# A change to a kernel

A Trainium2 kernel in raw Bass. Each change is traced through the code before it is run; then its result is given, and at the end why.

## The kernel

This version passes the check below. Parts that the changes do not touch are left out, as marked.

~~~python
import concourse.bass as bass
from concourse import mybir
from contextlib import ExitStack
F32 = mybir.dt.float32
F32R = mybir.dt.float32r
I32 = mybir.dt.int32
BF16 = mybir.dt.bfloat16
F16 = mybir.dt.float16
ALU = mybir.AluOpType
ACT = mybir.ActivationFunctionType
AX = mybir.AxisListType.X
P = 128
D = 16
# ... lines 14 to 35 stand in the diff
          edge_emb, w_ih, w_hh, b_ih, b_hh, out):
    NODES, EDGES = x.shape[0], src.shape[0]
    RELS, BASES = w_comp.shape
    TYPES = edge_emb.shape[0]
    CHUNKS = -(-EDGES // (P * CHUNK))
    CHUNKS += CHUNKS % 2
    COLS = CHUNKS * CHUNK
    LAST = EDGES - (P - 1) * COLS
    FULL = LAST // CHUNK // 2 * 2
    ROWS = P * COLS
    TILES = -(-NODES // P)
    TAIL = NODES - (TILES - 1) * P
    GROUP = 7
    GROUPS = TILES // GROUP
    REST = 112
    RD = D + 1
    RW = RELS * RD
    BANKS = 3
    BW = RW // BANKS
    PICK = CHUNKS + 1
    PICK_AT = P
    PICKS = TILES // 2
    assert TILES % 4 == 2 and 2 * RW <= 2 * CHUNK * 2 * D
    assert TILES % GROUP == 0 and GROUPS % 2 == 0 and CHUNK % 2 == 0 and RW % BANKS == 0 and BW <= 512
    assert 0 < LAST <= COLS and TILES <= P
    PAIRS = CHUNKS // 2
    SUM_BANKS = 7
    SUM_TILES = TILES // SUM_BANKS
    assert TILES % SUM_BANKS == 0 and SUM_TILES * 2 * D <= 512 and TILES * 2 * D <= COLS
    BLOCKS = 5
    BLOCK_TILES = -(-TILES // BLOCKS)
    BLOCK_W = BLOCK_TILES * D
    PADDED = BLOCKS * BLOCK_TILES
    STACKS = 4
    STACK_TILES = PADDED // STACKS
    FIFTH, FIFTH_BITS = 205, 10
# ... lines 72 to 78 stand in the diff
    OWN_RUNS = TILES - STATE_RUNS - CAT_RUNS - SUM0_RUNS - 2 * SUM1_RUNS
    STRIP = 32
    assert TYPES <= STRIP
    LEFT_PARTS = (0, 0, 0, 1, 1, 1, 2, 2)
    RIGHT_PARTS = (0, 1, 2, 0, 1, 2, 0, 1)
    assert len(LEFT_PARTS) * D == P
    ctx = ExitStack()
    with ctx:
        def sb(name, shape, dt=F32):
            return ctx.enter_context(nc.sbuf_tensor(name, shape, dt))
        def ps(name, shape, dt=F32):
            return ctx.enter_context(nc.psum_tensor(name, shape, dt))
        def sem(name):
            return ctx.enter_context(nc.semaphore(name))
        def sems(name):
            return [sem(f"{name}_{h}") for h in range(2)]
        relation_dram = nc.dram_tensor("relation_mats", (D * RELS, D), F32).ap()
        table0 = nc.dram_tensor("relation_table", (TILES * P * RELS, RD), F32).ap()
        table1 = nc.dram_tensor("type_table", (TILES * P * TYPES, D), F32).ap()
# ... lines 98 to 101 left out
        node_halves = sb("node_halves", [P, 2, BLOCKS, D, BLOCK_TILES], F32R)
# ... lines 103 to 106 left out
        types_sb = sb("types_sb", [P, COLS + 2 * CHUNK], I32)
        dst_sb = sb("dst_sb", [P, COLS + 1], I32)
        dst_before = sb("dst_before", [P, 1], I32)
        dst_after = sb("dst_after", [P, 1], I32)
        whole = sb("whole", [P, COLS])
        ident = sb("ident", [P, P])
        ident_bf = sb("ident_bf", [P, P], BF16)
        ones = sb("ones", [P, P])
        iota_i = sb("iota_i", [P, 2 * P], I32)
        run_start = sb("run_start", [P, 1], I32)
        zero_row = sb("zero_row", [1, 2 * D])
        wcT = sb("wcT", [BASES, RELS])
        basis = sb("basis", [BASES, D * D])
        mats = sb("mats", [RELS, D * D])
        Ws_sb = sb("Ws_sb", [D, D])
        WaT = sb("WaT", [D, 3])
        WaB = sb("WaB", [D, 3, P])
        rel_stack = sb("rel_stack", [P, RW], BF16)
        he_w = sb("he_w", [P, D])
# ... lines 126 to 140 stand in the diff
        parts_size = 3 * PADDED * D // 2
        work = sb("work", [P, max(work_at[-1], parts_size)])
        hot_tile, source, src_dot = [work[:, work_at[k]:work_at[k + 1]] for k in range(3)]
        hot_tile = hot_tile.rearrange("p (h c j) -> p h c j", h=2, c=SHARE)
        source = source.rearrange("p (c f) -> p c f", f=D)
        src_dot = src_dot.rearrange("p (c f) -> p c f", f=D)
        node_parts = work[:, 0:parts_size].bitcast(BF16).rearrange(
            "p (k g f j) -> p k g f j", k=3, g=STACKS, f=D)
        dst_w = sb("dst_w", [P, D])
        dst_score = sb("dst_score", [P, TILES])
        type_w = sb("type_w", [D, TYPES, D])
        gate_w = sb("gate_w", [2 * D + 2, 4 * D])
        xT = sb("xT", [P, 2, P], BF16)
        t0_buf = sb("t0_buf", [P, 2, RW])
        t0_flat = t0_buf[:, :, :].rearrange("p h c -> p (h c)")
        pick_size, in_size = QUAD * D * BLOCK_TILES, QUAD * D * D
        assert pick_size + in_size <= 2 * RW
        picked = t0_flat[:, 0:pick_size].rearrange("p (t f j) -> p t f j", t=QUAD, f=D)
        by_in = t0_flat[:, pick_size:pick_size + in_size].rearrange("p (t o i) -> p t o i", t=QUAD, o=D)
# ... lines 160 to 165 left out
        rows1 = rows0[:, :, :, 0:D]
# ... lines 167 to 194 left out
        has = edge_hi
        node_id = sb("node_id", [P, TILES], I32)
        node_f = sb("node_f", [P, TILES])
        first = sb("first", [P, 4])
# ... lines 199 to 215 left out
        t1_buf = t0_buf[:, :, 0:GROUP * TYPES * D]
# ... lines 217 to 219 left out
        ps_banks = ps("ps_table", [P, 2 * BANKS, 512])
        ps_table = [ps_banks[:, h * BANKS:(h + 1) * BANKS, :] for h in range(2)]
        assert QUAD + QUAD * D * D // 512 == 2 * BANKS
        by_type = ps_banks[:, QUAD:2 * BANKS, :].rearrange("p b e -> p (b e)").rearrange(
            "p (t o i) -> p t o i", t=QUAD, i=D)
# ... lines 225 to 229 left out
        assert 2 * CHUNK <= PICK_AT
# ... lines 231 to 268 left out
        match_step = sems("match_step")
        keys_set, match_ps, match_sb, match_set = sems("keys_set"), sems("match_ps"), sems("match_sb"), sems("match_set")
        types_in = sem("types_in")
        score_step, rows_scored = sem("score_step"), sem("rows_scored")
        looked_up = sems("looked_up")
        picked_set = sems("picked_set")
        products_ps, products_used, rows_made = sems("products_ps"), sems("products_used"), sems("rows_made")
# ... lines 276 to 297 left out
        table1_v = table1.rearrange("(t p r) f -> p t (r f)", p=P, r=TYPES)
# ... lines 299 to 302 left out
        match_bank = ps_misc[:, :].bitcast(F16).rearrange("p (k e) -> p k e", k=2)
        sum_banks = [ps_table[h][:, b, :] for h in range(2) for b in range(BANKS)] + [ps_misc[:, :]]
        pick_bank = ps_hist[:, PICK_AT:PICK_AT + 2 * P // 2].rearrange("p (t k) -> p t k", t=2)
        def runs_view(rows, count):
            return rows.bitcast(I32)[:, 0:count * CHUNK].rearrange("p (t c) -> p t c", c=CHUNK)
        run_parts = [
            (own_runs[:, 0:OWN_RUNS // 2, :], 0),
            (own_runs[:, OWN_RUNS // 2:OWN_RUNS, :], OWN_RUNS // 2),
            (runs_view(state[:, :, :].rearrange("p t f -> p (t f)"), STATE_RUNS), OWN_RUNS),
            (runs_view(cat[:, :, :, :].rearrange("p h t f -> p (h t f)"), CAT_RUNS), OWN_RUNS + STATE_RUNS),
            (runs_view(sums0[:, :, :, :].rearrange("p h t f -> p (h t f)"), SUM0_RUNS),
             OWN_RUNS + STATE_RUNS + CAT_RUNS),
            (runs_view(sums1[:, :, :, :].rearrange("p h t f -> p (h t f)"), SUM1_RUNS),
             OWN_RUNS + STATE_RUNS + CAT_RUNS + SUM0_RUNS),
            (runs_view(out_buf[:, :, :, :].rearrange("p h t f -> p (h t f)"), SUM1_RUNS),
             OWN_RUNS + STATE_RUNS + CAT_RUNS + SUM0_RUNS + SUM1_RUNS),
        ]
        def out_of_order(eng):
            eng.wait_ge(order_flag, 1)
            return eng.If(eng.value_load(disorder[0:1, 0:1], min_val=0, max_val=1))
        WEIGHTS_IN, X_IN, EDGES_IN, LATE_IN, HE_IN = 4 * 16, 2 * 16, 12 * 16, 13 * 16, 16
        SUMS_IN = 16 * GROUP
# ... lines 325 to 331 stand in the diff
            with nc.allow_non_contiguous_dma(reason="small weights, transposed once"):
                sp.dma_start(wcT[:, :], w_comp.rearrange("r b -> b r")).then_inc(weights_in, 16)
                sp.dma_start(basis[:, :].rearrange("b (i o) -> b i o", o=D),
                             weight.rearrange("b i o -> (b i o)").rearrange("(i b o) -> b i o", i=D, b=BASES)
                             ).then_inc(weights_in, 16)
                sp.dma_start(Ws_sb[:, :], Ws).then_inc(weights_in, 16)
                sp.dma_start(WaT[:, :], Wa.rearrange("a (k o) -> o (a k)", o=D)).then_inc(weights_in, 16)
                sp.dma_start(x_sb[:, 0:TILES - 1, :],
                             x[0:(TILES - 1) * P, :].rearrange("(t p) f -> p t f", p=P)).then_inc(x_in, 16)
                sp.wait_ge(pads_set, 1)
                sp.dma_start(x_sb[0:TAIL, TILES - 1, :], x[(TILES - 1) * P:NODES, :]).then_inc(x_in, 16)
                sp.wait_ge(mats_sb, 1)
                sp.dma_start(relation_dram.rearrange("(i r) o -> r i o", r=RELS),
                             mats[:, :].rearrange("r (i o) -> r i o", o=D)).then_inc(mats_out, 16)
                sp.wait_ge(mats_out, 16)
                sp.dma_start(rel_w[:, :, 0:D], relation_dram.rearrange("(r i) o -> i r o", i=D)).then_inc(rel_in, 16)
                sp.dma_start(rel_rows[:, :, :], relation_dram.rearrange("(r i) o -> r i o", i=D)).then_inc(rel_in, 16)
# ... lines 349 to 354 left out
            def store_tile(t, k):
                sp.wait_ge(t0_sb, t + 1)
                sp.dma_start(table0_v[:, bass.ds(t, 1), :], t0_tiles[k].unsqueeze(1)).then_inc(t0_out[k], 16)
# ... lines 358 to 362 left out
            with nc.allow_non_contiguous_dma(reason="small weights, transposed once"):
                for k in range(2):
                    sp.dma_start(emb_sb[k * STRIP:k * STRIP + TYPES, :], edge_emb).then_inc(late_in, 16)
                sp.dma_start(type_w[:, :, :], edge_emb.rearrange("t (m h) -> h t m", h=D)).then_inc(late_in, 16)
                for w, row, own in ((w_ih, 0, 2 * D), (w_hh, D, 3 * D)):
                    sp.dma_start(gate_w[row:row + D, 0:2 * D], w[0:2 * D, :].rearrange("g i -> i g")
                                 ).then_inc(late_in, 16)
                    sp.dma_start(gate_w[row:row + D, own:own + D], w[2 * D:3 * D, :].rearrange("g i -> i g")
                                 ).then_inc(late_in, 16)
                for b, row, own in ((b_ih, 2 * D, 2 * D), (b_hh, 2 * D + 1, 3 * D)):
                    b = b.rearrange("(a g) -> a g", a=1)
                    sp.dma_start(gate_w[row:row + 1, 0:2 * D], b[:, 0:2 * D]).then_inc(late_in, 16)
                    sp.dma_start(gate_w[row:row + 1, own:own + D], b[:, 2 * D:3 * D]).then_inc(late_in, 16)
# ... lines 376 to 384 left out
            for n in range(FULL, CHUNKS):
# ... lines 386 to 389 left out
                at = min(n * CHUNK, LAST - left)
                sp.wait_ge(he_tail, 16 * (n - FULL + 1))
                sp.dma_start(he[P - 1:P, h, 0:left, :], he_last[:, at:at + left, :]).then_inc(he_in[h], 16)
            def sum_edges(layer, scan, width):
                rows = scan[0:ROWS, :].rearrange("(p c) f -> p c f", c=COLS)
                def load(c):
                    wait_past(sp, spread_set, c + layer * COLS)
                    sp.dma_start(edge_row[:, 0:width].unsqueeze(1), rows[:, bass.ds(c, 1), :]).then_inc(edge_in, 16)
# ... lines 398 to 408 left out
            sp.dma_start(types_sb[0:REST, 0:COLS], body[0:REST, :]).then_inc(types_in, 16)
            sp.dma_start(types_sb[REST:P - 1, 0:COLS], body[REST:P - 1, :]).then_inc(types_in, 16)
            sp.dma_start(types_sb[P - 1:P, 0:LAST], last).then_inc(types_in, 16)
# ... lines 412 to 436 left out
        def _(pool):
# ... lines 438 to 441 left out
            pool.iota(less_key[:, :], pattern=[[-P, BLOCKS]], base=0, channel_multiplier=-1,
# ... lines 443 to 451 left out
            def gather(rows, table, index, width, landed, before=lambda k: None):
                pool.sem_inc(gather_begun, 1)
                for k in range(width):
                    before(k)
                    pool.indirect_dma_start(out=rows[:, k, :], out_offset=None, in_=table,
                                            in_offset=bass.IndirectOffsetOnAxis(ap=index[:, k:k + 1], axis=0)
                                            ).then_inc(landed, 16)
            def beside_look_ups(lay, m):
                def wait(k):
                    if k == 0 or lay.columns_before(k) > lay.columns_before(k - 1):
                        pool.wait_ge(looked_up[lay.n], m * lay.share + lay.columns_before(k))
# ... lines 463 to 465 left out
            for rows, first_tile in run_parts:
                for k in range(rows.shape[1]):
                    t = first_tile + k
                    pool.wait_ge(run_row_set, t // 2 + 1)
                    pool.indirect_dma_start(out=rows[:, k, :], out_offset=None, in_=dst_rows,
                                            in_offset=bass.IndirectOffsetOnAxis(ap=run_row[:, t:t + 1], axis=0)
                                            ).then_inc(runs_in, 16)
            def add_carries(layer, scan, scan_out, width):
# ... lines 474 to 476 left out
                pool.indirect_dma_start(out=scan, out_offset=bass.IndirectOffsetOnAxis(ap=fix_row[:, 0:1], axis=0),
                                        in_=carry[:, 0:width], in_offset=None, compute_op=ALU.add
# ... lines 479 to 481 left out
            def pair(i):
                for h in range(2):
# ... lines 484 to 487 left out
                    gather(rows0[:, h, :, :], table0, idx[:, h, :], layers[0].own, rows0_in[h],
# ... lines 489 to 503 left out
            def pair(i):
                for h in range(2):
                    pool.wait_ge(idx1_set[h], i + 1)
                    wait_past(pool, scan1_set[h], i)
                    for half in range(2):
                        pool.wait_ge(t1_out[half], 16 * (GROUPS // 2))
                    gather(rows1[:, h, :, :], table1, idx[:, h, :], layers[1].own, rows1_in[h],
# ... lines 511 to 525 left out
        def _(pe):
# ... lines 527 to 554 left out
                    for b in range(BANKS):
                        last = pe.matmul(ps_table[h][:, b, 0:BW], xT[:, h, :], rel_stack[:, b * BW:(b + 1) * BW],
                                         start=True, stop=True)
                    last.then_inc(t0_ps, 1)
            pair(0)
            with pe.Fori(1, TILES // 2) as i:
                pair(i)
            pe.wait_ge(order_set, 1)
            pe.wait_ge(xT_sb, TILES + 1)
            pe.matmul(ps_misc[:, 3 * P:3 * P + 1], ones[:, :], ordered[:, 0:1], start=True, stop=True
                      ).then_inc(order_ps, 1)
            pe.wait_ge(flags_set, 1)
            for k in range(2):
                last = pe.matmul(ps_misc[0:2 * D, k * P:(k + 1) * P], flag_cols[:, k, :], ident[:, :],
                                 start=True, stop=True)
            last.then_inc(flags_ps, 1)
            def spread_quad(lay, m, parity, q):
# ... lines 572 to 579 stand in the diff
            def look_up(lay, m, parity, q, duo):
                pe.wait_ge(match_set[lay.n], lay.quads_done(m, q))
                if isinstance(m, int) and m == 0 and q == 0:
                    pe.wait_ge(product_mats_set[lay.n], 1)
# ... lines 584 to 607 stand in the diff
                for q in range(lay.quads):
                    if q < lay.quads - 1:
                        spread_quad(lay, m, parity, q + 1)
                    elif not last:
                        spread_quad(lay, m + 1, 1 - parity, 0)
                    for duo in range(QUAD // DUO):
                        look_up(lay, m, parity, q, duo)
                    products(lay, m, parity, q)
            spread_quad(layers[0], 0, 0, 0)
            chunk_by_products(layers[0], 0, 0, False)
            def pair(i, last=False):
                for h in range(2):
                    if not (last and h == 1):
                        chunk_by_products(layers[0], i * 2 + (h + 1), (h + 1) % 2, last)
            pair(0)
            with pe.Fori(1, PAIRS - 1) as i:
                pair(i)
# ... lines 625 to 631 left out
            def sum_edges(layer, width):
                def add(c):
# ... lines 634 to 639 left out
                with out_of_order(pe):
                    add(0)
                    with pe.Fori(1, COLS - 1) as c:
                        add(c)
                    add(COLS - 1)
            sum_edges(0, 2 * D)
            spread_quad(layers[1], 0, 0, 0)
            def turn(h, lo, hi):
                for k in range(GROUP):
                    bank = ps_misc if k < 4 else ps_hist
                    last = pe.transpose(bank[0:hi - lo, (k % 4) * P:(k % 4 + 1) * P],
                                        cat[:, h, k, lo:hi], ident[:, :])
# ... lines 652 to 691 left out
        def _(act):
            with nc.allow_non_contiguous_dma(reason="one column"):
                act.wait_ge(pads_set, 1)
                act.wait_ge(rel_in, 32)
                for a, to, at in ((src, src_sb, 0), (type_90, types_sb, 0), (dst, dst_sb, 1)):
                    body, last = edge_views(a)
                    act.dma_start(to[0:REST, at:at + COLS], body[0:REST, :]).then_inc(edges_in, 16)
                    act.dma_start(to[REST:P - 1, at:at + COLS], body[REST:P - 1, :]).then_inc(edges_in, 16)
                    act.dma_start(to[P - 1:P, at:at + LAST], last).then_inc(edges_in, 16)
                dst_body, dst_last = edge_views(dst)
                act.dma_start(dst_before[1:P, :], dst_body[:, COLS - 1:COLS]).then_inc(edges_in, 16)
                act.dma_start(dst_after[0:P - 2, :], dst_body[1:P - 1, 0:1]).then_inc(edges_in, 16)
                act.dma_start(dst_after[P - 2:P - 1, :], dst_last[:, 0:1]).then_inc(edges_in, 16)
            act.wait_ge(xT_ps, 1)
            act.copy(xT[:, 0, :], xT_bank).then_inc(xT_sb, 1)
            def table_tile(t, h, k, stored):
                act.wait_ge(xT_ps, t + 2)
                act.copy(xT[:, 1 - h, :], xT_bank).then_inc(xT_sb, 1)
                act.wait_ge(t0_ps, t + 1)
                wait_past(act, t0_out[k], stored * 16)
                act.copy(t0_tiles[k].rearrange("p (b c) -> p b c", b=BANKS), ps_table[h][:, :, 0:BW]).then_inc(t0_sb, 1)
            def four(i):
                for k in range(4):
                    table_tile(i * 4 + (k + 2), k % 2, k, i + (k >= 2))
            for k in range(2):
                table_tile(k, k, k + 2, 0)
            four(0)
            with act.Fori(1, TILES // 4) as i:
# ... lines 720 to 738 stand in the diff
                one_hot(lay, 1, 1, 0)
                def pair(i, last=False):
                    for h in range(2):
                        m = i * 2 + (h + 1)
                        if not (last and h == 1):
                            for q in range(1, lay.quads):
                                one_hot(lay, m, 1 - h, q)
                        if not last:
                            one_hot(lay, m + 1, h, 0)
                        act.wait_ge(scan_set[h], i + 1)
                        act.dma_start(stored[:, col(i * 2 + h), :], kept[:, h, :, :]).then_inc(scan_out[h], 16)
                pair(0)
                with act.Fori(1, PAIRS - 1) as i:
                    pair(i)
                pair(PAIRS - 1, True)
            one_hot(layers[0], 0, 0, 0)
            chunks_out(layers[0], scan0_v, scanned, scan0_set, scan0_out)
# ... lines 756 to 784 left out
                    act.activation(cand[:, :, :], tmp[:, :, :], ACT.Tanh).then_inc(cand_set, 1)
                    if not (last and h == 1):
                        rows_out(g + 1)
                    act.wait_ge(var_set, g + (GROUPS + 1))
                    act.activation(std[:, :], stat[:, 3, :], ACT.Sqrt).then_inc(std_set, 1)
            rows_out(0)
            pair(0)
            with act.Fori(1, GROUPS // 2 - 1) as i:
                pair(i)
            pair(GROUPS // 2 - 1, True)
        @block.vector
        def _(dve):
            prep_n = [0]
            def step(ins):
                prep_n[0] += 1
                ins.then_inc(prep, 1)
                dve.wait_ge(prep, prep_n[0])
# ... lines 802 to 807 stand in the diff
            for a in (src_sb, types_sb):
                pad_edges(a)
            dve.memset(dst_sb[96:P, 1 + LAST:1 + COLS], NODES)
            dve.memset(dst_sb[:, 0:1], -1)
            dve.memset(dst_before[:, :], -1)
            dve.memset(dst_after[:, :], TILES * P)
            dve.memset(gate_w[:, :], 0.0)
            dve.memset(zero_row[:, :], 0.0)
            dve.memset(ones[:, :], 1.0)
            dve.memset(catT[2 * D:2 * D + 2, :], 1.0)
            dve.memset(node_row[:, TILES:TILES + 2 * GROUP], 0)
            dve.memset(pass_on[:, 0:1], 0.0)
            dve.memset(endsT[:, :], 0.0).then_inc(pads_set, 1)
            def split(value, rest, parts):
                step(dve.tensor_copy(parts[0], value))
                step(dve.tensor_tensor(rest, value, parts[0], ALU.subtract))
                step(dve.tensor_copy(parts[1], rest))
# ... lines 825 to 829 left out
            def halve_nodes(nodes, lo=0, hi=BLOCK_TILES):
                return halve(nodes.rearrange("p (j g) f -> p g f j", g=BLOCKS)[:, :, :, lo:hi],
                             whole[:, 0:PADDED * D].rearrange("p (g f j) -> p g f j", g=BLOCKS, f=D)[:, :, :, lo:hi],
                             [node_halves[:, k, :, :, lo:hi] for k in range(2)])
# ... lines 834 to 838 left out
            for k in range(3):
                last = dve.tensor_copy(WaB[:, k, :], WaT[:, k:k + 1].to_broadcast([D, P]))
# ... lines 841 to 846 left out
            dve.tensor_copy(less_type[:, 0:1], less_key[:, 0:1])
            step(dve.tensor_scalar(type_i[:, :], node_id[:, 0:1], STRIP - 1, None, ALU.bitwise_and))
            dve.tensor_scalar(less_type[:, 1:2], type_i[:, :], -1.0, None, ALU.mult)
            dve.wait_ge(x_in, X_IN)
            split_nodes(x_sb[:, :, :]).then_inc(x_parts_set, 1)
            def stack_tile(j, g):
                for part in range(3):
                    at, count = LEFT_PARTS.index(part), LEFT_PARTS.count(part)
                    last = dve.tensor_copy(x_tile[:, g % 2, at:at + count, :],
                                            node_parts[:, part, g, :, bass.ds(j, 1)].rearrange("p f o -> p o f")
                                            .to_broadcast([P, count, D]))
# ... lines 858 to 865 left out
            step(dve.tensor_copy(rel_w[:, :, D:RD], score_ps[0:D, 0:1].unsqueeze(1).to_broadcast([D, RELS, 1])))
# ... lines 867 to 870 left out
            def index(lay, n, h, done):
                edges = bass.ds(n * CHUNK, lay.own)
                dve.scalar_tensor_tensor(out=idx[:, h, 0:lay.own], in0=src_sb[:, edges], scalar=float(lay.kinds),
                                         in1=lay.edge_types[:, edges], op0=ALU.mult, op1=ALU.add).then_inc(done[h], 1)
# ... lines 875 to 883 left out
            for k in range(2):
                last = dve.tensor_scalar(bound[:, k, :], shift[:, :], bounds[:, k:k + 1], None, ALU.add)
# ... lines 886 to 894 left out
            def count(i):
# ... lines 896 to 899 left out
                dve.tensor_tensor(below[:, :, :], pick_bank[:, :, 0:CHUNKS],
                                  node_f[:, nodes].unsqueeze(2).to_broadcast([P, 2, CHUNKS]), ALU.is_le
                                  ).then_inc(pick_step, 1)
                done(2)
                dve.tensor_reduce(counted[:, :], below[:, :, :], AX, ALU.add).then_inc(pick_step, 1)
                done(3)
                dve.tensor_tensor(found[:, :].unsqueeze(2), pick_bank[:, :, CHUNKS:PICK], counted[:, :].unsqueeze(2),
                                  ALU.add).then_inc(pick_step, 1)
# ... lines 908 to 925 left out
            def target_scores():
                by_target = whole[:, 0:TILES * D].rearrange("p (t f) -> p t f", f=D)
                step(dve.tensor_tensor(by_target, x_sb[:, 0:TILES, :],
                                       dst_w[:, :].unsqueeze(1).to_broadcast([P, TILES, D]), ALU.mult))
                step(dve.tensor_reduce(dst_score[:, :], by_target, AX, ALU.add))
            def target_order():
                step(dve.tensor_tensor(whole[:, 0:COLS - 1], dst_sb[:, 2:1 + COLS], dst_sb[:, 1:COLS], ALU.is_ge))
                step(dve.tensor_reduce(ordered[:, 1:2], whole[:, 0:COLS - 1], AX, ALU.add))
                dve.tensor_scalar(ordered[:, 2:3], ordered[:, 1:2], float(COLS - 1), None, ALU.is_equal)
                step(dve.tensor_tensor(ordered[:, 3:4], dst_sb[:, 1:2], dst_before[:, :], ALU.is_ge))
                dve.tensor_tensor(ordered[:, 0:1], ordered[:, 2:3], ordered[:, 3:4], ALU.mult).then_inc(order_set, 1)
            def first_targets():
                step(dve.tensor_copy(first[:, 0:1], dst_sb[:, 1:2]))
                step(dve.tensor_scalar(whole[:, :], dst_sb[:, 1:1 + COLS], first[:, 0:1], None, ALU.is_equal))
                step(dve.tensor_reduce(first[:, 1:2], whole[:, :], AX, ALU.add))
                dve.tensor_tensor(fix_row[:, :], run_start[:, :], first[:, 1:2], ALU.add)
                dve.tensor_scalar(first[:, 2:3], first[:, 1:2], float(COLS), None, ALU.is_equal)
            def tiles_from(lo, hi):
                with dve.Fori(lo, hi) as j:
# ... lines 945 to 965 left out
            step(dve.tensor_scalar(ordered[:, 2:3], ordered[:, 1:2], 0.5, None, ALU.mult))
            step(dve.scalar_tensor_tensor(out=first[:, 3:4], in0=dst_sb[:, 1:2], scalar=ordered[:, 2:3],
                                          in1=dst_before[:, :], op0=ALU.add, op1=ALU.is_equal))
            dve.tensor_copy(flag_cols[:, :, :], first[:, 2:4].unsqueeze(2).to_broadcast([P, 2, 2 * D])
# ... lines 970 to 972 left out
            step(dve.tensor_tensor(pass_on[:, 1:P], ps_misc[0:2 * D, 0:P - 1], take_in[:, 1:P], ALU.mult))
            def continues(n):
                return dve.scalar_tensor_tensor(out=cont, in0=dst_sb[:, bass.ds(n * CHUNK + 1, CHUNK)],
                                                scalar=ordered[:, 2:3], in1=dst_sb[:, col(n)],
                                                op0=ALU.add, op1=ALU.is_equal)
            def scan(kept, h, at, f, messages):
                return dve.tensor_tensor_scan(kept[:, h, :, at + f], cont, messages[:, :, f],
                                              kept[:, 1 - h, CHUNK - 1, at + f:at + f + 1], ALU.mult, ALU.add)
            ROW_STEPS, KEY_STEPS = 1, 3
            def keys(lay, m, parity, base):
                edges = bass.ds(m * CHUNK + lay.own, lay.share)
                own = slice(0, lay.share)
                dve.tensor_scalar(match_i[:, 0, own], src_sb[:, edges], P.bit_length() - 1, None,
                                  ALU.logical_shift_right).then_inc(match_step[lay.n], 1)
                dve.wait_ge(match_step[lay.n], base + 1)
                wait_past(dve, match_ps[lay.n], (m - 1) * lay.quads)
                dve.tensor_copy(match_cols[:, parity, 1, own], lay.edge_types[:, edges])
                dve.tensor_scalar(match_i[:, 1, own], match_i[:, 0, own], float(FIFTH), None, ALU.mult
                                  ).then_inc(match_step[lay.n], 1)
                dve.wait_ge(match_step[lay.n], base + 2)
                dve.tensor_scalar(match_i[:, 1, own], match_i[:, 1, own], FIFTH_BITS, None,
                                  ALU.logical_shift_right).then_inc(match_step[lay.n], 1)
                dve.wait_ge(match_step[lay.n], base + 3)
                dve.scalar_tensor_tensor(out=match_cols[:, parity, 0, own], in0=match_i[:, 1, own],
                                         scalar=-float(BLOCKS * P), in1=src_sb[:, edges], op0=ALU.mult, op1=ALU.add)
                dve.tensor_tensor(hot_tile[:, parity, own, :],
                                  match_i[:, 1, own].unsqueeze(2).to_broadcast([P, lay.share, BLOCK_TILES]),
# ... lines 1000 to 1027 stand in the diff
                                  src_w[:, :].unsqueeze(1).to_broadcast([P, own, D]), ALU.mult
                                  ).then_inc(score_step, 1)
                dve.wait_ge(score_step, m + 1)
                dve.tensor_reduce(rows0[:, half, lay.own:CHUNK, D], src_dot[:, 0:own, :], AX, ALU.add
                                  ).then_inc(rows_scored, 1)
            def chunk_rows(lay, m, parity, last, between=lambda q: None):
                steps = m * (lay.quads * ROW_STEPS + KEY_STEPS) + KEY_STEPS
                for q in range(lay.quads):
                    base = steps + q * ROW_STEPS
                    if q == lay.quads - 3 and not last:
                        keys(lay, m + 1, 1 - parity, base)
                    if q >= lay.quads - 3 and not last:
                        base = base + KEY_STEPS
                    make_rows(lay, m, parity, q, base, between)
                if lay.n == 0:
                    score_rows(lay, m, parity)
            STEPS = 3
            def chunk_done(i, h, k):
                dve.wait_ge(chunk_step, i * (2 * STEPS) + (h * STEPS + k))
            def edge_scores(i, h):
                continues(i * 2 + h)
                dve.wait_ge(he_in[h], i * HE_IN + HE_IN)
                dve.tensor_tensor(he_dot[:, :, :], he[:, h, :, :],
                                  he_w_ps.unsqueeze(1).to_broadcast([P, CHUNK, D]), ALU.mult).then_inc(chunk_step, 1)
                chunk_done(i, h, 1)
                dve.tensor_reduce(score, he_dot[:, :, :], AX, ALU.add).then_inc(he_used[h], 1)
            def weigh_messages(i, h):
# ... lines 1055 to 1057 left out
                dve.wait_ge(rows_made[0], layers[0].quads_done(n, layers[0].quads - 1))
                dve.wait_ge(rows0_in[h], i * (16 * layers[0].own) + 16 * layers[0].own)
                index(layers[0], n + 2, h, idx0_set)
                dve.tensor_tensor(score, score, rows0[:, h, :, D], ALU.add).then_inc(chunk_step, 1)
                chunk_done(i, h, 2)
                dve.tensor_tensor(weighted[:, :, :], rows0[:, h, :, 0:D],
                                  score.unsqueeze(2).to_broadcast([P, CHUNK, D]), ALU.mult
# ... lines 1065 to 1076 left out
            def pair(i, last=False):
                for h in range(2):
# ... lines 1079 to 1085 left out
                    if last and h == 1:
                        for q in range(layers[0].quads):
# ... lines 1088 to 1090 left out
            def end_rows():
                def runs_done(k):
                    dve.wait_ge(runs_step, k)
                for n, (rows, first_tile) in enumerate(run_parts):
                    count = rows.shape[1]
                    own = slice(first_tile, first_tile + count)
                    nodes = node_id[:, own].unsqueeze(2).to_broadcast([P, count, CHUNK])
                    marks = whole[:, 0:count * CHUNK].rearrange("p (t c) -> p t c", c=CHUNK)
                    dve.wait_ge(runs_in, 16 * TILES)
                    dve.tensor_tensor(marks, rows, nodes, ALU.is_le).then_inc(runs_step, 1)
                    runs_done(4 * n + 1)
                    dve.tensor_reduce(up_to[:, own], marks, AX, ALU.add).then_inc(runs_step, 1)
                    runs_done(4 * n + 2)
                    dve.tensor_tensor(marks, rows, nodes, ALU.is_equal).then_inc(runs_step, 1)
                    runs_done(4 * n + 3)
                    dve.tensor_reduce(has[:, own], marks, AX, ALU.max).then_inc(runs_step, 1)
                    runs_done(4 * n + 4)
                base = 4 * len(run_parts)
                dve.scalar_tensor_tensor(out=up_to[:, :], in0=run_row[:, :], scalar=float(CHUNK), in1=up_to[:, :],
                                         op0=ALU.mult, op1=ALU.add).then_inc(runs_step, 1)
                runs_done(base + 1)
                dve.tensor_scalar(up_to[:, :], up_to[:, :], float(-1 - ROWS), None, ALU.add).then_inc(runs_step, 1)
                runs_done(base + 2)
                dve.tensor_tensor(up_to[:, :], up_to[:, :], has[:, :], ALU.mult).then_inc(runs_step, 1)
                runs_done(base + 3)
                dve.tensor_scalar(node_row[:, 0:TILES], up_to[:, :], float(ROWS), None, ALU.add
# ... lines 1117 to 1126 left out
            def carries(layer, width, kept, all_scanned):
# ... lines 1128 to 1130 left out
                dve.tensor_tensor(endsT[0:width, 1:P], ps_misc[0:width, 0:P - 1], take_in[0:width, 1:P], ALU.mult
                                  ).then_inc(carry_step, 1)
                dve.wait_ge(carry_step, 2 + 3 * layer)
                dve.tensor_tensor_scan(carryT[0:width, :], pass_on[0:width, :], endsT[0:width, :], 0.0,
                                       ALU.mult, ALU.add).then_inc(carry_step, 1)
# ... lines 1136 to 1138 left out
            def sum_edges(layer, width):
                EDGE_STEPS = 3
                def spread(c):
# ... lines 1142 to 1156 left out
                    dve.tensor_tensor(whole[:, 0:TILES * width].rearrange("p (t f) -> p t f", f=width),
                                      edge_hi[:, :].unsqueeze(2).to_broadcast([P, TILES, width]),
                                      edge_row[:, 0:width].unsqueeze(1).to_broadcast([P, TILES, width]), ALU.mult
# ... lines 1160 to 1177 left out
            type_top = whole[0:2 * STRIP, 0:D * D]
            step(dve.tensor_scalar(type_top.bitcast(I32), emb_sb[:, :].bitcast(I32), -(1 << 12), None,
                                   ALU.bitwise_and))
            dve.tensor_copy(type_mats[0:STRIP, :], type_top[0:STRIP, :])
            dve.tensor_tensor(type_mats[STRIP:2 * STRIP, :], emb_sb[STRIP:2 * STRIP, :],
                              type_top[STRIP:2 * STRIP, :], ALU.subtract).then_inc(product_mats_set[1], 1)
# ... lines 1184 to 1189 left out
            def layernorm(done, group, result):
                def bc(s):
                    return s.unsqueeze(2).to_broadcast([P, GROUP, D])
                dve.tensor_reduce(stat[:, 0, :], val[:, :, :], AX, ALU.add).then_inc(ln_step, 1)
                done(1)
                dve.tensor_scalar(stat[:, 1, :], stat[:, 0, :], -1.0 / D, None, ALU.mult).then_inc(ln_step, 1)
                done(2)
                dve.tensor_tensor(tmp[:, :, :], val[:, :, :], bc(stat[:, 1, :]), ALU.add).then_inc(ln_step, 1)
                done(3)
                dve.tensor_tensor(val[:, :, :], tmp[:, :, :], tmp[:, :, :], ALU.mult).then_inc(ln_step, 1)
                done(4)
                dve.tensor_reduce(stat[:, 2, :], val[:, :, :], AX, ALU.add).then_inc(ln_step, 1)
                done(5)
                dve.tensor_scalar(stat[:, 3, :], stat[:, 2, :], 1.0 / D, EPS, ALU.mult, ALU.add).then_inc(var_set, 1)
# ... lines 1204 to 1206 left out
                return dve.tensor_tensor(result, tmp[:, :, :], bc(stat[:, 0, :]), ALU.mult)
            PER0 = 2 + LN_STEPS
            def pair(i):
                for h in range(2):
# ... lines 1211 to 1216 left out
                    dve.tensor_tensor(tmp[:, :, :], sums0[:, h, :, D:2 * D],
                                      dst_score[:, tiles(g)].unsqueeze(2).to_broadcast([P, GROUP, D]), ALU.mult
                                      ).then_inc(ln_step, 1)
                    done(1)
                    dve.tensor_tensor(tmp[:, :, :], tmp[:, :, :], sums0[:, h, :, 0:D], ALU.add).then_inc(sums0_used, 1)
                    dve.wait_ge(sums0_used, g + 1)
                    dve.tensor_tensor(val[:, :, :], tmp[:, :, :], x_sb[:, tiles(g), :], ALU.add).then_inc(ln_step, 1)
                    done(2)
                    layernorm(lambda k: done(2 + k), g, cat[:, h, :, D:2 * D]).then_inc(y_set, 1)
            EARLY = (GROUPS - 2) * GROUP // BLOCKS
# ... lines 1227 to 1233 left out
            halve_nodes(state[:, :, :], EARLY, BLOCK_TILES).then_inc(node_parts_set, 1)
# ... lines 1235 to 1240 left out
            def pair(i, last=False):
                for h in range(2):
                    n = i * 2 + h
                    def with_quad(q):
# ... lines 1245 to 1247 left out
                        if q == 1:
                            dve.wait_ge(cont_set, n + 1)
                            dve.wait_ge(rows_made[1], layers[1].quads_done(n, layers[1].quads - 1))
                            dve.wait_ge(rows1_in[h], i * (16 * layers[1].own) + 16 * layers[1].own)
                            index(layers[1], n + 2, h, idx1_set)
                            wait_past(dve, scan1_out[h], i * 16)
                        if q in (1, 2):
                            for f in range((q - 1) * D // 2, q * D // 2):
                                last_scan = scan(scanned1, h, 0, f, rows1[:, h, :, :])
                        if q == 2:
                            last_scan.then_inc(scan1_set[h], 1)
                    if last and h == 1:
                        for q in range(layers[1].quads):
# ... lines 1261 to 1271 left out
            def take_in_sums(i, h, ahead):
                g, half = i * 2 + (h + ahead), (h + ahead) % 2
                dve.tensor_copy(cat[:, half, :, D:2 * D], state[:, tiles(g), :])
                dve.wait_ge(sums1_in[half], (i + (h + ahead) // 2) * SUMS_IN + SUMS_IN)
                group_rows(g + 2, half, group1_set)
                dve.tensor_copy(cat[:, half, :, 0:D], sums1[:, half, :, :]).then_inc(m_set, 1)
            def pair(i, last=False):
                for h in range(2):
# ... lines 1280 to 1286 left out
                    dve.tensor_tensor(tmp[:, :, :], pre[:, :, 3 * D:4 * D], gates[:, :, 0:D], ALU.mult
                                      ).then_inc(ln_step, 1)
                    done(1)
                    dve.tensor_tensor(tmp[:, :, :], pre[:, :, 2 * D:3 * D], tmp[:, :, :], ALU.add).then_inc(pre_set, 1)
# ... lines 1291 to 1295 left out
                    dve.tensor_tensor(val[:, :, :], val[:, :, :], gates[:, :, D:2 * D], ALU.mult).then_inc(ln_step, 1)
                    done(3)
                    dve.tensor_tensor(val[:, :, :], val[:, :, :], cand[:, :, :], ALU.add).then_inc(gates_used, 1)
                    dve.wait_ge(gates_used, g + 1)
                    dve.tensor_tensor(val[:, :, :], val[:, :, :], old, ALU.add).then_inc(ln_step, 1)
# ... lines 1301 to 1324 left out
~~~

## The check

Each version is built for the chip and then run in the instruction-level simulator with its race detector on. The run must end, and the outputs must be finite and agree with the reference within bounds. A version can fail by a data race, a semaphore race, a deadlock, NaN or inf, wrong values, a read of memory that it has not written, or a refusal by the build. The simulator fills memory that was never written with NaN and refuses most reads of bytes that still belong to an earlier tile.

## Change 1, to the kernel above

~~~diff
--- before.py
+++ after.py
@@ -14,22 +14,27 @@
 EPS = 1e-5
 CHUNK = 62
 QUAD, DUO = 4, 2
-QUADS = (6, 6)
+GROUPS_OF = ((4, 4, 4, 4, 4, 4), (4, 4, 4, 4, 4, 3, 3))
 LEAD = 2
 class Layer:
     def __init__(self, n, edge_types, kinds, strips, mats, rows):
         self.n, self.edge_types, self.kinds = n, edge_types, kinds
-        self.quads = QUADS[n]
+        self.groups = GROUPS_OF[n]
+        self.quads = len(self.groups)
+        self.first = [sum(self.groups[:q]) for q in range(self.quads)]
         self.strips, self.mats, self.rows = strips, mats, rows
-        self.share = self.quads * QUAD
+        self.share = sum(self.groups)
         self.own = CHUNK - self.share
-        self.duos = self.share // DUO
+        assert min(self.groups) > DUO and max(self.groups) == QUAD
+        self.duos = self.quads * (QUAD // DUO)
     def columns_before(self, k):
         return min(self.share, -(-k * self.share // self.own) + LEAD)
     def half(self, parity, q):
         return (parity * self.quads + q) % 2
     def picks_done(self, m, q, duo):
-        return m * self.duos + (q * QUAD // DUO + duo + 1)
+        return m * self.duos + (q * (QUAD // DUO) + duo + 1)
+    def duo_columns(self, q, duo):
+        return range(duo * DUO, min(duo * DUO + DUO, self.groups[q]))
     def quads_done(self, m, q):
         return m * self.quads + (q + 1)
 def build(nc, x, src, dst, edge_attr, type_8, type_90, Ws, Wa, weight, w_comp,
@@ -72,7 +77,7 @@
     assert PADDED == TILES + 2 and PADDED % STACKS == 0
     assert all(t * FIFTH >> FIFTH_BITS == t // BLOCKS for t in range(PADDED))
     assert BLOCK_W <= 512 and DUO < BANKS and DUO * D * D <= 512
-    SHARE = max(QUADS) * QUAD
+    SHARE = max(sum(groups) for groups in GROUPS_OF)
     STATE_RUNS = TILES * D // CHUNK
     CAT_RUNS = 2 * GROUP * 2 * D // CHUNK
     SUM0_RUNS, SUM1_RUNS = 2 * GROUP * 2 * D // CHUNK, 2 * GROUP * D // CHUNK
@@ -126,15 +131,14 @@
         rel_rows = sb("rel_rows", [RELS, D, D])
         rel_mats = sb("rel_mats", [RELS, 2, D, D], F32R)
         emb_sb = sb("emb_sb", [2 * STRIP, D * D])
-        type_mats = sb("type_mats", [2 * STRIP, D * D], F32R)
+        type_mats = sb("type_mats", [P, D * D], F32R)
         ident_f16 = sb("ident_f16", [P, P], F16)
         less_key = sb("less_key", [P, BLOCKS])
         type_i = sb("type_i", [P, 1], I32)
         less_type = sb("less_type", [P, 2])
         match_i = sb("match_i", [P, 2, SHARE], I32)
         match_cols = sb("match_cols", [P, 2, 2, SHARE], F16)
-        hot_key = sb("hot_key", [P, 2, BLOCKS, QUAD * P], F32R)
-        hot_type = sb("hot_type", [P, 2, QUAD * P], F32R)
+        hot = sb("hot", [P, 2, BLOCKS + 1, QUAD * P], F32R)
         src_w = sb("src_w", [P, D])
         work_sizes = [2 * SHARE * BLOCK_TILES, SHARE * D, SHARE * D]
         work_at = [sum(work_sizes[:k]) for k in range(len(work_sizes) + 1)]
@@ -325,7 +329,7 @@
         layers = [
             Layer(0, types_sb, RELS, RELS,
                   [rel_mats[:, k, :, :].rearrange("r o i -> r (o i)") for k in range(2)], rows0),
-            Layer(1, types_sb, TYPES, 2 * STRIP, [type_mats[:, :]], rows1),
+            Layer(1, types_sb, TYPES, P, [type_mats[:, :]], rows1),
         ]
         @block.sync
         def _(sp):
@@ -572,8 +576,8 @@
                 pe.wait_ge(keys_set[lay.n], m + 1)
                 wait_past(pe, match_sb[lay.n], m * lay.quads + q)
                 for k in range(2):
-                    for c in range(QUAD):
-                        at = q * QUAD + c
+                    for c in range(lay.groups[q]):
+                        at = lay.first[q] + c
                         last = pe.transpose(match_bank[:, k, c * P:(c + 1) * P],
                                             match_cols[:, parity, k, at:at + 1].to_broadcast([P, P]), ident_f16[:, :])
                 last.then_inc(match_ps[lay.n], 1)
@@ -584,24 +588,24 @@
                     if lay.n == 1:
                         pe.wait_ge(node_parts_set, 1)
                         pe.wait_ge(t1_sb, GROUPS)
-                columns = [(t, slice((duo * DUO + t) * P, (duo * DUO + t + 1) * P)) for t in range(DUO)]
+                columns = [(c, slice(c * P, (c + 1) * P)) for c in lay.duo_columns(q, duo)]
                 before = (m, q - 1) if q > 0 else (m - 1, lay.quads - 1)
                 wait_past(pe, picked_set[lay.n], lay.picks_done(*before, duo))
                 b = lay.half(parity, q)
-                for t, edges in columns:
+                for c, edges in columns:
                     for g in range(BLOCKS):
                         for half in range(2):
-                            last = pe.matmul(ps_banks[:, duo * DUO + t, 0:BLOCK_W], hot_key[:, b, g, edges],
+                            last = pe.matmul(ps_banks[:, c, 0:BLOCK_W], hot[:, b, g, edges],
                                              node_halves[:, half, g, :, :].rearrange("p f j -> p (f j)"),
                                              start=(g == 0 and half == 0), stop=(g == BLOCKS - 1 and half == 1))
                     last.then_inc(looked_up[lay.n], 1)
             def products(lay, m, parity, q):
                 wait_past(pe, products_used[lay.n], lay.quads_done(m, q - 1))
                 b = lay.half(parity, q)
-                for c in range(QUAD):
+                for c in range(lay.groups[q]):
                     for k, mats_part in enumerate(lay.mats):
                         last = pe.matmul(by_type[:, c, :, :].rearrange("p o i -> p (o i)"),
-                                         hot_type[0:lay.strips, b, c * P:(c + 1) * P],
+                                         hot[0:lay.strips, b, BLOCKS, c * P:(c + 1) * P],
                                          mats_part, start=(k == 0), stop=(k == len(lay.mats) - 1))
                 last.then_inc(products_ps[lay.n], 1)
             def chunk_by_products(lay, m, parity, last):
@@ -720,19 +724,17 @@
                 four(i)
             def one_hot(lay, m, parity, q):
                 quad = m * lay.quads + q
-                own = slice(0, lay.strips)
                 act.wait_ge(match_ps[lay.n], quad + 1)
                 wait_past(act, products_ps[lay.n], lay.quads_done(m, q - 2))
                 b = lay.half(parity, q)
-                types = hot_type[own, b, :]
+                edges = slice(0, lay.groups[q] * P)
                 for g in range(BLOCKS):
-                    act.activation(hot_key[:, b, g, :], match_bank[:, 0, :], ACT.Abs, bias=less_key[:, g:g + 1])
-                act.activation(types, match_bank[own, 1, :], ACT.Abs, bias=less_type[own, lay.n:lay.n + 1]
-                               ).then_inc(match_sb[lay.n], 1)
+                    act.activation(hot[:, b, g, edges], match_bank[:, 0, edges], ACT.Abs, bias=less_key[:, g:g + 1])
+                act.activation(hot[:, b, BLOCKS, edges], match_bank[:, 1, edges], ACT.Abs,
+                               bias=less_type[:, lay.n:lay.n + 1]).then_inc(match_sb[lay.n], 1)
                 act.wait_ge(match_sb[lay.n], quad + 1)
-                act.activation(hot_key[:, b, :, :], hot_key[:, b, :, :].bitcast(F32), ACT.Relu, bias=ones[:, 0:1], scale=-1.0)
-                act.activation(types, types.bitcast(F32), ACT.Relu, bias=ones[own, 0:1], scale=-1.0
-                               ).then_inc(match_set[lay.n], 1)
+                act.activation(hot[:, b, :, edges], hot[:, b, :, edges].bitcast(F32), ACT.Relu, bias=ones[:, 0:1],
+                               scale=-1.0).then_inc(match_set[lay.n], 1)
             def chunks_out(lay, stored, kept, scan_set, scan_out):
                 for q in range(1, lay.quads):
                     one_hot(lay, 0, 0, q)
@@ -802,6 +804,7 @@
             dve.memset(x_sb[:, TILES - 1:PADDED, :], 0.0)
             dve.memset(state[:, TILES:PADDED, :], 0.0)
             dve.memset(emb_sb[:, :], 0.0)
+            dve.memset(type_mats[2 * STRIP:P, :], 0.0)
             def pad_edges(a):
                 dve.memset(a[96:P, LAST:COLS], 0)
                 return dve.memset(a[:, COLS:COLS + 2 * CHUNK], 0)
@@ -1000,28 +1003,29 @@
                                   iota_i[:, 0:BLOCK_TILES].unsqueeze(1).to_broadcast([P, lay.share, BLOCK_TILES]),
                                   ALU.is_equal).then_inc(keys_set[lay.n], 1)
             def make_rows(lay, m, half, q, base, between):
+                size, own = lay.groups[q], lay.first[q]
                 for duo in range(QUAD // DUO):
-                    own = q * QUAD + duo * DUO
+                    columns = lay.duo_columns(q, duo)
+                    lo, hi = columns[0], columns[-1] + 1
                     if duo == 1:
                         between(q)
-                    dve.wait_ge(looked_up[lay.n], m * lay.share + (own + DUO))
-                    dve.tensor_tensor(picked[:, duo * DUO:(duo + 1) * DUO, :, :],
-                                      ps_banks[:, duo * DUO:(duo + 1) * DUO, 0:BLOCK_W].rearrange(
-                                          "p t (f j) -> p t f j", f=D),
-                                      hot_tile[:, half, own:own + DUO, :].unsqueeze(2).to_broadcast(
-                                          [P, DUO, D, BLOCK_TILES]), ALU.mult).then_inc(picked_set[lay.n], 1)
-                own = q * QUAD
-                sources = source[:, own:own + QUAD, :]
+                    dve.wait_ge(looked_up[lay.n], m * lay.share + (own + hi))
+                    dve.tensor_tensor(picked[:, lo:hi, :, :],
+                                      ps_banks[:, lo:hi, 0:BLOCK_W].rearrange("p t (f j) -> p t f j", f=D),
+                                      hot_tile[:, half, own + lo:own + hi, :].unsqueeze(2).to_broadcast(
+                                          [P, hi - lo, D, BLOCK_TILES]), ALU.mult).then_inc(picked_set[lay.n], 1)
+                sources = source[:, own:own + size, :]
                 dve.wait_ge(picked_set[lay.n], lay.picks_done(m, q, 1))
-                dve.tensor_reduce(sources, picked[:, :, :, :], AX, ALU.add).then_inc(match_step[lay.n], 1)
+                dve.tensor_reduce(sources, picked[:, 0:size, :, :], AX, ALU.add).then_inc(match_step[lay.n], 1)
                 dve.wait_ge(match_step[lay.n], base + 1)
                 wait_past(dve, rows_made[lay.n], lay.quads_done(m, q - 1))
                 dve.wait_ge(products_ps[lay.n], lay.quads_done(m, q))
-                dve.tensor_tensor(by_in[:, :, :, :], by_type, sources.unsqueeze(2).to_broadcast([P, QUAD, D, D]),
+                dve.tensor_tensor(by_in[:, 0:size, :, :], by_type[:, 0:size, :, :],
+                                  sources.unsqueeze(2).to_broadcast([P, size, D, D]),
                                   ALU.mult).then_inc(products_used[lay.n], 1)
                 dve.wait_ge(products_used[lay.n], lay.quads_done(m, q))
-                dve.tensor_reduce(lay.rows[:, half, lay.own + own:lay.own + own + QUAD, 0:D],
-                                  by_in[:, :, :, :], AX, ALU.add).then_inc(rows_made[lay.n], 1)
+                dve.tensor_reduce(lay.rows[:, half, lay.own + own:lay.own + own + size, 0:D],
+                                  by_in[:, 0:size, :, :], AX, ALU.add).then_inc(rows_made[lay.n], 1)
             def score_rows(lay, m, half):
                 own = lay.share
                 dve.tensor_tensor(src_dot[:, 0:own, :], source[:, 0:own, :],
~~~

### Trace

1. The diff, in order.
 - `GROUPS_OF` gives layer 0 six groups of 4 and layer 1 groups (4,4,4,4,4,3,3); `Layer` gains `groups`, `first` and `duo_columns`; `share`, `duos`, `picks_done` change.
 - `SHARE` becomes 26; `match_i`, `match_cols`, `hot_tile`, `source`, `src_dot` follow it.
 - `type_mats` grows to P partitions; `hot_key` and `hot_type` merge into `hot` [P,2,6,512].
 - Layer 1's `strips` goes from 64 to P.
 - PE: `spread_quad`, `look_up`, `products` loop over the group size.
 - ACT: `one_hot` covers all partitions and `edges`, with one Relu for keys and types.
 - DVE: a memset of `type_mats[64:128]`; `make_rows` uses `columns`, `size`, `own`.

2. Constants. `TILES` must be 2 mod 4, a multiple of 14 and 3 mod 5 (`PADDED == TILES + 2`, five blocks), at most 128: 98. So `PADDED` = 100, `BLOCK_TILES` = 20, `BLOCK_W` = 320. Layer 1: quads 7, share 26, own 36, first (0,4,8,12,16,20,23), duos 14. Layer 0: quads 6, share 24, own 38, duos 12, as before. The assertion `min(self.groups) > DUO` holds as 3 > 2.

3. Space and views. `work_sizes` is 1040 + 416 + 416 = 1872 words. `parts_size` is 3*100*16/2 = 2400, so `work` keeps its 2400. `match_i` goes from 192 to 208 bytes, `match_cols` likewise, and `hot` is 2*6*512*4 = 24576, the sum of the two old tensors (20480 + 4096). The sizes grow by 32 bytes a partition; the full sum cannot be formed from printed lines. Do the moved `source` and `src_dot` overwrite live `node_parts`? All lie inside `work`, where `node_parts` feeds DVE's `stack_tile` copies into `x_tile`; `keys` and `make_rows` come later on the same engine, with `step` waits between that cover those copies.

4. Does double buffering of `hot` survive an odd quad count? `half` is (parity*7+q)%2, and parity is m%2, so it equals the global quad number modulo 2. Chunk 0 runs 0,1,0,1,0,1,0; chunk 1 starts at 1. ACT waits `products_ps` past m*7+q-1, meaning all quads up to two before. PE issues `products` after `look_up`, and the Trainium skill's TensorE page says matmuls complete in program order, so both readers of that half are finished. At the layer change ACT needs `match_ps[1]` >= 1, which PE produces only after layer 0's products. Closed by that increment.

5. `match_bank` is one bank used quad after quad. `spread_quad` waits `match_sb` past m*7+q: the previous quad's Abs reads have finished. With a group of 3 the transposes write columns 0 to 383 of each k, and `edges = slice(0, 3*P)` reads exactly those. The half k=1 starts at element 512, a word boundary, and each 128-wide run is even, which satisfies the 2-byte transpose rule on the skill's PSUM page.

6. Are the newly read partitions written? `match_bank[:, 1, edges]` comes from a transpose with output [P,P], so all 128 partitions hold data. `less_type` column 0 is copied whole from `less_key`, an iota over `[:, :]`; column 1 is computed whole from `type_i`. So the merged Relu on `hot[:, b, :, edges]` finds Abs output in every block and partition. It waits `match_sb >= quad + 1`, attached to the last Abs, with the five key Abs ahead on ACT's FIFO queue. No NaN enters.

7. Layer 1's product now contracts 128 rows: `hot[0:128, b, BLOCKS, ...]` against `type_mats`. Bias column 1 is -(p & 31), so each type is hot in four strips. Rows 0 to 31 hold the top part, 32 to 63 the remainder, and 64 to 127 zeros: top + rest + 0 + 0. The later writes touch only `[0:STRIP]` and `[STRIP:2*STRIP]`, so the zeros stay. The memset runs on DVE long before `product_mats_set[1]`, with `step` waits between, and PE waits `product_mats_set[lay.n], 1` before the first look-up, ahead of products. Is the memset legal? Start partition 64 with 64 partitions, a 4-byte dtype and SBUF output are in order; the Trainium skill does not say anything of a memset in F32R, whose zero is the same bits as fp32.

8. Pick counts. PE increments `looked_up` once a column. Chunk 0, q=0: DVE waits 2, then 4. Chunk 0, q=5 (first 20): columns 0,1 wait 22; `duo_columns` gives range(2,3), so hi=3 and the wait is 23. q=6: 25, then 26. Chunk 1 begins at 26+2 = 28. Every value matches PE's cumulative count.

9. `picked_set` has two increments a quad: q=6 of chunk 0 reaches 14, and chunk 1 q=0 duo 0 is 14+0+0+1 = 15. `look_up` at chunk 1 q=0 waits on (0, 6, duo), 13 or 14. Bank 3 is skipped in q=5 and q=6; before chunk 1 rewrites it, the wait for 14 also covers its last DVE read in q=4. No collision in banks 0 to 3.

10. `by_type` occupies banks 4 and 5 ([4,16,16] words). PE waits `products_used` for the prior quad before rewriting. DVE reads only `0:size`, which `products` wrote this quad. `picked[:, 0:size]` and `by_in[:, 0:size]` are also freshly written, their readers gated by `picks_done(m, q, 1)` and `products_used`.

11. Row coverage. Layer 1 writes rows 36+0 up to 36+23+3 = 62 = `CHUNK`, gathers 36 columns, and DVE waits `16 * layers[1].own` a chunk = 576. `idx` uses `0:lay.own`, below layer 0's 38. All 62 columns are written.

12. `match_step`: chunk m has base m*(7+3)+3. Chunk 0: q 0 to 3 wait 4 to 7; `keys` at q=4 starts from base 7 and waits 8, 9, 10; then q=4 waits 11, q=5 12, q=6 13. Chunk 1 begins at base 13. Consistent.

13. Hang question. `columns_before(35)` is min(26, 26+2) = 26, reachable. `with_quad` acts at q = 0, 1 and 2, still present with seven quads, and `rows_made[1]` is tested with `layers[1].quads - 1`. `keys` for m+1 precede by two quads the spread that needs them. The Pool chunk argument stands in left-out lines.

14. Nothing printed fails. The riskiest new access is PE's read of `type_mats[64:128]`, closed by the memset and `pe.wait_ge(product_mats_set[lay.n], 1)`; residual doubt lies in the F32R memset and unseen shapes. The forecast is a pass.

Verdict before the run: it passes the check (chance of passing: 85 in 100).

### Result

The version was refused by the build.

~~~text
AssertionError: memset: ap has dtype dt.float32r, which MEMSET cannot write (the compiler back end fails NEFF generation with NCC_IXCG864, an ISA check); memset a float32 bitcast of the access pattern instead, ap.bitcast(dt.float32), which fills it with the constant's float32 bits (a float32r matmul truncates the low 12 mantissa bits of whatever the tile holds)
  line 1327, in kernel: build(nc, *args, result)
  line 797, in build: @block.vector
  line 807, in _: dve.memset(type_mats[2 * STRIP:P, :], 0.0)
~~~

## Trying a fix

Step 7 of the trace names this access and leaves it in doubt. The message settles it: MEMSET cannot write dt.float32r, the dtype of `type_mats`, in line 807, `dve.memset(type_mats[2 * STRIP:P, :], 0.0)`. A repair has to memset the float32 bitcast of the same slice.

~~~diff
--- before.py
+++ after.py
@@ -805,5 +805,5 @@
             dve.memset(state[:, TILES:PADDED, :], 0.0)
             dve.memset(emb_sb[:, :], 0.0)
-            dve.memset(type_mats[2 * STRIP:P, :], 0.0)
+            dve.memset(type_mats[2 * STRIP:P, :].bitcast(F32), 0.0)
             def pad_edges(a):
                 dve.memset(a[96:P, LAST:COLS], 0)
~~~

The bitcast slice has dtype float32, which the message itself recommends, and zero has no low mantissa bits to lose, so partitions 64 to 127 hold exact zeros for the product. The shape and the order of events stay the same. New risk is small: a rule that float32r matmul operands must be written as float32r, or a fault in counts that the early refusal hid. The traced counts agree, so a pass is likely. Chance of passing: 82 in 100.

The patched version passed the check.

The run confirms the one-line patch: the build accepts the memset and the outputs pass, though the patched version was not run on a chip. For the check the fault is cured. No wait was added and no part of the change was given up. The text before the patch says that step 7 "leaves it in doubt", but that step calls the access "in order"; it is step 14 that speaks of "residual doubt".

## Why change 1 failed

What decides the case is the dtype of the access pattern, not the bytes written; that rule comes from the message. Before the change the tensor had `2 * STRIP` rows, all written by `dve.tensor_copy` and `dve.tensor_tensor`, so it needed no memset. Through the bitcast, rows 64 to 127 receive the bits of 0.0, all zero. Truncating low mantissa bits changes nothing, and those rows add nothing to the product.

On a chip. The build refuses this version, so no program exists and nothing reaches a chip.

The trace in hindsight. Step 7 reached the failing line and closed it wrongly. It called a "4-byte dtype and SBUF output" in order and leaned on a zero that "is the same bits as fp32". Equal bits show that the value is right. They do not show that the instruction may carry that output dtype. Step 14 repeated the point as "residual doubt" and still forecast a pass. Its "Nothing printed fails" is false, since the refused line is printed in the diff.

The printed code gave a warning. The other memset targets whose declarations are printed, such as `emb_sb`, `gate_w`, `zero_row` and `ones`, are F32, and `types_sb`, `dst_sb`, `dst_before` and `dst_after` are I32. The printed writers of `type_mats` and `hot` are a copy, a subtraction and activations. That made the memset a pairing of instruction and dtype that the printed lines had not used before.

The 98 tiles of step 2, the look-up and pick counts of steps 8 and 9 and the `match_step` values of step 12 hold on a recount, and the run of the patched version agrees with them.

To carry over. When a change adds a memset, look up the declared dtype of its target: a float32r access pattern is refused, and a float32 bitcast of the same bytes is accepted. Matching size and matching bits do not make the dtype legal for the instruction.
